# A change to a kernel

A Trainium2 kernel in raw Bass. Each change is traced through the code before it is run; then its result is given, and at the end why.

## The inputs

From the reference program:

~~~python
kernel_name = 'mk_cond_seq_d2_seqx_r8_58cd03'
~~~

The reference program's inputs, by name, type and shape:

~~~text
x: float32 [2, 512, 128]
cond_1024: float32 [2, 128]
L0_cond_ln1_g: float32 [128]
L0_cond_ln1_b: float32 [128]
L0_cond_ln2_g: float32 [128]
L0_cond_ln2_b: float32 [128]
L0_cond_ada_w: float32 [128, 768]
L0_cond_ada_b: float32 [768]
L0_cond_grid_wq: float32 [128, 128]
L0_cond_grid_wk: float32 [128, 128]
L0_cond_grid_wv: float32 [128, 128]
L0_cond_grid_wo: float32 [128, 128]
L0_cond_reg_wq: float32 [128, 128]
L0_cond_reg_wk: float32 [128, 128]
L0_cond_reg_wv: float32 [128, 128]
L0_cond_reg_wo: float32 [128, 128]
L0_cond_ent_wq: float32 [128, 128]
L0_cond_ent_wk: float32 [128, 128]
L0_cond_ent_wv: float32 [128, 128]
L0_cond_ent_wo: float32 [128, 128]
L0_cond_sem_wq: float32 [128, 128]
L0_cond_sem_wk: float32 [128, 128]
L0_cond_sem_wv: float32 [128, 128]
L0_cond_sem_wo: float32 [128, 128]
L0_cond_fus_wg: float32 [512, 4]
L0_cond_fus_bg: float32 [4]
L0_cond_fus_wo: float32 [128, 128]
L0_cond_ffn_w1: float32 [128, 512]
L0_cond_ffn_w2: float32 [512, 128]
L0_cond_ffn_w3: float32 [128, 512]
L1_cond_norm_g: float32 [128]
L1_cond_norm_b: float32 [128]
L1_cond_Wq: float32 [128, 128]
L1_cond_bq: float32 [128]
L1_cond_Wk: float32 [128, 128]
L1_cond_bk: float32 [128]
L1_cond_Wv: float32 [128, 128]
L1_cond_bv: float32 [128]
L1_cond_emb_W: float32 [128, 256]
L1_cond_emb_b: float32 [256]
L1_cond_sn_g: float32 [128]
L1_cond_sn_b: float32 [128]
L1_cond_out_W: float32 [128, 128]
L1_cond_out_b: float32 [128]
~~~

## The kernel

This version passes the check below. Parts that the changes do not touch are left out, as marked.

~~~python
from contextlib import ExitStack
import concourse.bass as bass
from concourse import mybir
F32 = mybir.dt.float32
BF16 = mybir.dt.bfloat16
ALU = mybir.AluOpType
ACT = mybir.ActivationFunctionType
AX = mybir.AxisListType
P = 128
B, S, D = 2, 512, 128
T = B * S
NT = T // P
QT = S // P
H, DH = 16, 8
G = 4
NG = H // G
F = 512
FT = F // P
SCALE = 1.0 / DH ** 0.5
TERMS = 6
DATA = TERMS * DH
HALF = P // 2
BIAS = 3 * QT
MROW = DATA + BIAS
PARTS = 3
CROWS = HALF - DATA
OUTS = 16 * 2 * 3
LOADS = 16 * 2 * 2
STEPS = 2 * B * NG
VW = 32
WARM = 15
WARM_S = 20
T_AT = (5, 7, 9, 11)
O_AT = (10, 11)
BULK = 112
HEADS = (1, 0, 3, 2)
LOC_SOFT = 4
WO_EVAC = 11
MT_EVAC = 17
C_GAIN, C_BIAS, C_NG, C_NB, C_BK, C_COND, C_ADA, C_END = 0, 3, 6, 7, 8, 9, 11, 17
A_W, A_ID, A_GW, A_HM, A_LM, A_END = (C_END + n for n in (0, 768, 896, 1152, 1280, 1304))
R_G, R_BQ, R_BV, R_OB, R_COND, R_FB, R_END = 0, 256, 384, 512, 640, 896, 900
W_WO, W_FWO, W_FWG, W_W1, W_W3, W_W2, W_QV, W_K, W_OUT, W_END = (
    0, 512, 640, 656, 1168, 1680, 2192, 2448, 2576, 2704)
def program(nc, x, pk_a, pk_b, pk_c, rows, cst_bf, stk_c, out):
    ctx = ExitStack()
    with ctx:
        def sb(name, shape, dt=F32):
            return ctx.enter_context(nc.sbuf_tensor(name, shape, dt))
        def sem(name):
            return ctx.enter_context(nc.semaphore(name))
        qk_dram = [[nc.dram_tensor(f"qk_{t}{s}", [B * NG, G, DH, TERMS, S], BF16).ap() for s in "kq"] for t in "gs"]
        x_sb = sb("x_sb", [P, NT, D])
        pa = sb("pa", [P, A_END])
        wb = sb("wb", [P, 1536])
        wc = sb("wc", [P, W_END])
        rw = sb("rw", [P, R_END])
        cb = sb("cb", [P, 6 * P], BF16)
        stk = sb("stk", [P, 4, 2, G // 2, S], BF16)
        nxb = sb("nx", [P, B, S])
        nxs = sb("nxs", [P, B, S])
        vc = sb("vc", [P, 2, B * NG, QT, G * DH])
        vb = sb("vb", [P, 4, QT, G, VW])
        prod = sb("prod", [P, 5 * NT * D])
        parts_mem = sb("parts", [P, 4, 3, B, S], BF16)
        kv = sb("kv", [P, 5, 2, NT, D])
        ql = sb("ql", [P, 2, NT, D])
        o_sb = sb("o_sb", [P, 2, QT, B * NG + 1, G * DH])
        oev = sb("oev", [P, S])
        mneg = sb("mneg", [P, 2, G * QT])
        mres = sb("mres", [P, 2, G * QT])
        mprt = sb("mprt", [P, 2, QT, G, PARTS], BF16)
        mrow = sb("mrow", [G * 3, 2, S], BF16)
        orec = sb("orec", [P, QT * G])
        mv = sb("mv", [P, 4, NT, 2])
        bst = sb("bst", [P, NT, 6])
        rstd = sb("rstd", [P, 4, NT])
        mhalf = sb("mhalf", [P, NT])
        sil = sb("sil", [P, 4, B])
        silb = sb("silb", [P, B, P])
        ada = sb("ada", [P, 6, B])
        ga = sb("ga", [P, 3, B])
        ba = sb("ba", [P, 3, B])
        gr = sb("gr", [P, B, 2 * D])
        ls = sb("ls", [P, 5 * NT * H])
        lsm = sb("lsm", [P, 2, NT * H])
        wop = sb("wop", [P, B, 4, D + 4])
        a_buf = parts_mem[:, :, :, :, :].rearrange("p a b c d -> p (a b c d)")[:, 0:8192].bitcast(F32) \
            .rearrange("p (n g s) -> p n g s", n=2, g=G)
        kvf = kv[:, :, :, :, :].rearrange("p a b c d -> p (a b c d)")
        resid = [kvf[:, S * k:S * (k + 1)] for k in range(3)]
        xh1 = kvf[:, 2048:3072].rearrange("p (t d) -> p t d", t=NT)
        pv = prod[:, :].rearrange("p (n t d) -> p n t d", n=5, t=NT)
        o_loc = pv[:, 1:4:2]
        woT_sb = oev[:, :].rearrange("p (i c) -> p i c", i=4)
        ident = pa[:, A_ID:A_ID + P]
        hmask = pa[:, A_HM:A_HM + P]
        lmask = pa[:, A_LM:A_LM + 3 * NT]
        ident_b = cb[:, 0:P]
        def ident_h(half, f):
            return cb[HALF * half:HALF * (half + 1), P * (2 + f):P * (3 + f)]
        def diag_h(half, f):
            return cb[HALF * half:HALF * (half + 1), P * (4 + f):P * (5 + f)]
        oT_sb = kvf[:, 0:2048].rearrange("p (n i c) -> p n i c", n=QT, i=4)
        xh = kvf[:, 2048:3072].rearrange("p (t d) -> p t d", t=NT)
        nT = kvf[:, 3072:4096].rearrange("p (b s) -> p b s", b=B)
        th = kvf[:, 4096:5120].rearrange("p (n s) -> p n s", n=2)
        hv = kvf[:, 5120:6144].rearrange("p (n s) -> p n s", n=2)
        q_sb = kvf[:, 6144:7168].rearrange("p (t d) -> p t d", t=NT)
        v_sb = kvf[:, 7168:8192].rearrange("p (t d) -> p t d", t=NT)
        ctx_sb = kvf[:, 8192:8448].rearrange("p (b d) -> p b d", b=B)
        kx = kvf[:, 8448:9472].rearrange("p (b s) -> p b s", b=B)
        u_sb = a_buf.rearrange("p n g s -> p (n g s)").rearrange("p (f b s) -> p f b s", f=FT, b=B)
        kt_sb = prod[:, 0:1024].rearrange("p (t d) -> p t d", t=NT)
        qT_sb = prod[:, 1024:2048].rearrange("p (b s) -> p b s", b=B)
        hT = prod[:, 2048:3072].rearrange("p (b s) -> p b s", b=B)
        t4 = prod[:, 3072:4096].rearrange("p (b s) -> p b s", b=B)
        xgb = prod[:, 4096:5120].rearrange("p (t d) -> p t d", t=NT)
        small = ql[:, 0].rearrange("p t d -> p (t d)")
        gate = small[:, 0:32].rearrange("p (k j c) -> p k j c", k=NT // 2, j=2)
        gate_r = small[:, 32:48].rearrange("p (k n j) -> p k n j", k=NT // 2, n=2)
        gate_3 = small[:, 48:80].rearrange("p (k j c) -> p k j c", k=NT // 2, j=2)
        qmx = small[:, 96:224].rearrange("p (b c) -> p b c", b=B)
        qsm = small[:, 224:352].rearrange("p (b c) -> p b c", b=B)
        ksm = small[:, 352:368].rearrange("p (b c) -> p b c", b=B)
        cgb = small[:, 368:624].rearrange("p (b d) -> p b d", b=B)
        cgh = small[:, 624:880].rearrange("p (b d) -> p b d", b=B)
        OUT_BANKS = ((0, 1, 7), (2, 3, 4), (0, 1, 6), (0, 1, 7))
        OW = D + 4
        LAST = ((0, 1, 7), (2, 3, 4))
        ps = ctx.enter_context(nc.psum_tensor("ps", [P, 8, 512], F32))
        def bank(i):
            return ps[:, i, :]
        names = """warm_in warmed x0_in x1_in pa_in pg_in wqk_in wb_in wo_in wc_in rg_in rw_in cb_in cst_in grid0_out sem0_out
          grid1_out sem1_out kv_moved out_done dve_chain act_chain gp_chain tanh_c siluT silb_ready ada_mm gr_mm ga_ready gr_ready var1 rstd1 xh1_ready xT1
          nx_ready nxs_ready qk_mm part1 resid1 part2 part3 tok_mm tok_act ones_set
          primed s_ready s_max split_step m_split mt_ready mt_evac st_ready st_free a_free o_evac ot_ready o_norm o_rec
          loc_scores loc_max loc_soft loc_exp loc_sum loc_inv loc_out
          woT woT_sb fold_mm fold_sb oT oT_sb p_mm logits gate_exp x1_step
          var2 rstd2 xh2_ready xT2 nx2 h_mm h_tanh h_v u_ready y_mm x2_done
          var3 rstd3 xh3_ready xT3 nx3 qv_mm k_mm q_max qv_ready q_exp k_max k_exp kt_mm kt_sb ctx_mm ctx_sb qT qT_sb
          yl_mm var4 rstd4 xh4_ready xT4 h4 h4_tanh u4 z_mm o_ready gb_ready""".split()
        sm = {n: sem(n) for n in names}
        load_done = [sem(f"load_done{u}") for u in range(4)]
        v_done = [sem(f"v_done{u}") for u in range(4)]
        m_done = [[sem(f"m_done{u}_{p}") for p in range(2)] for u in range(4)]
        def chainer(eng, s):
            count = [0]
            def link(ins):
                count[0] += 1
                ins.then_inc(s, 1)
                eng.wait_ge(s, count[0])
            return link
        block = ctx.enter_context(nc.Block())
        qk_out = [[sm["grid0_out"], sm["grid1_out"]], [sm["sem0_out"], sm["sem1_out"]]]
        @block.sync
        def _(sp):
            xs = x.rearrange("b (t p) d -> b p t d", p=P)
            sp.dma_start(x_sb[:, 0:QT, :], xs[0]).then_inc(sm["x0_in"], 16)
            sp.dma_start(pa[:, 0:A_GW], pk_a[:, 0:A_GW]).then_inc(sm["pa_in"], 16)
            sp.dma_start(wb[:, 0:512], pk_b[:, 0:512]).then_inc(sm["wqk_in"], 16)
            sp.dma_start(x_sb[:, QT:NT, :], xs[1]).then_inc(sm["x1_in"], 16)
            sp.dma_start(wb[:, 512:1536], pk_b[:, 512:1536]).then_inc(sm["wb_in"], 16)
            sp.dma_start(cb[:, :], cst_bf).then_inc(sm["cb_in"], 16)
            sp.dma_start(pa[:, A_GW:A_END], pk_a[:, A_GW:A_END]).then_inc(sm["pg_in"], 16)
            sp.dma_start(rw[:, R_G:R_BQ], rows[:, R_G:R_BQ]).then_inc(sm["rg_in"], 16)
            stk_r = stk[:, :, :, :, :].rearrange("r a b c d -> r (a b c d)")
            for half in range(2):
                sp.dma_start(stk_r[HALF * half + DATA:HALF * (half + 1), :], stk_c).then_inc(sm["cst_in"], 16)
            def parts_out(i):
                b, n = i // 4, i % 4
                ty, side = n // 2, n % 2
                dst = qk_dram[ty][side].rearrange("(b g) h d j q -> b (g h d) j q", b=B)[b]
                runs = ((5, 1, 0), (3, 2, 0), (0, 3, 0)) if side else ((0, 3, 0), (3, 2, 1), (5, 1, 2))
                for k, (j0, c, first) in enumerate(runs):
                    sp.wait_ge(sm[f"part{k + 1}"], i + 1)
                    src = parts_mem[:, n, first:first + (c if side else 1), b, :]
                    sp.dma_start(dst[:, j0:j0 + c, :], src if side else src.broadcast_to([P, c, S])) \
                        .then_inc(qk_out[ty][b], 16)
            def load(u, bg):
                for side in range(2):
                    src = qk_dram[u % 2][side].rearrange("n (p s) d j q -> n s (d j) p q", s=2)
                    for half in range(2):
                        sp.dma_start(stk[HALF * half:HALF * half + DATA, u, side, :, :], src[bg, half]) \
                            .then_inc(load_done[u], 16)
            def max_rows(step):
                u = step % 4
                sp.wait_ge(sm["mt_evac"], step + 1)
                for h in HEADS:
                    at = HALF * (h % 2) + MROW
                    sp.dma_start(stk[at:at + PARTS, u, 1, h // 2, :],
                                 mrow[PARTS * h:PARTS * (h + 1), u % 2, :]).then_inc(m_done[u][h // 2], 16)
            def neighbours():
                sp.wait_ge(sm["tok_act"], 3 * NT)
                for slot, to, at, edge, tile_to, tile_at in ((0, 1, 0, 0, 1, 0), (2, 0, 1, P - 1, 0, 1)):
                    far = P - 1 - edge
                    end = (NT - 1) * (edge > 0)
                    for dst, src in ((kv[to:to + BULK, slot], kv[at:at + BULK, 1]),
                                     (kv[to + BULK:to + P - 1, slot], kv[at + BULK:at + P - 1, 1]),
                                     (kv[edge:edge + 1, slot, :, tile_to:tile_to + NT - 1],
                                      kv[far:far + 1, 1, :, tile_at:tile_at + NT - 1]),
                                     (kv[edge:edge + 1, slot, :, end], kv[edge:edge + 1, 1, :, end])):
                        sp.dma_start(dst, src).then_inc(sm["kv_moved"], 16)
# ... lines 204 to 236 left out
            def inv_std(k, eps, t0, t1, var, ready):
                gp.wait_ge(*var)
                link(gp.tensor_scalar(rstd[:, k, t0:t1], mv[:, k, t0:t1, 1], eps, None, ALU.add))
                gp.tensor_tensor(rstd[:, k, t0:t1], rstd[:, k, t0:t1], mhalf[:, t0:t1], ALU.pow).then_inc(ready, 1)
# ... lines 241 to 253 left out
            def spread_v(n):
                u, bg = n % 4, n // 2
                gp.tensor_copy(vb[:, u, :, :, 0:DH].rearrange("p k h c -> p k h c"),
                               vc[:, u % 2, bg].rearrange("p k (h c) -> p k h c", h=G)).then_inc(v_done[u], 1)
# ... lines 258 to 279 left out
            def local_products(n0, n1):
                for n in range(n0, n1):
                    ins = gp.tensor_tensor(pv[:, n], kv[:, n, 0], ql[:, 0 if n < 3 else 1], ALU.mult)
                link(ins)
            def local_halve(n0, n1, w):
                g = slice(n0 * NT * H, n1 * NT * H)
                link(gp.tensor_tensor(pg[:, g, 0:w], pg[:, g, 0:w], pg[:, g, w:2 * w], ALU.add))
            def local_weights(n):
                w = ls[:, n * NT * H:(n + 1) * NT * H].unsqueeze(2).broadcast_to([P, NT * H, DH])
                link(gp.tensor_tensor(pv[:, n].rearrange("p t (h d) -> p (t h) d", d=DH),
                                      kv[:, n, 1].rearrange("p t (h d) -> p (t h) d", d=DH), w, ALU.mult))
# ... lines 291 to 350 left out
        def max_evac(act, step, par):
            act.wait_ge(sm["mt_ready"], step + 1)
            act.activation(mrow[:, par, :], bank(7)[0:3 * G, 0:S // 2].bitcast(BF16), ACT.Copy).then_inc(sm["mt_evac"], 1)
        @block.scalar
        def _(act):
# ... lines 356 to 359 left out
            def nx1(b):
                act.wait_ge(sm["xT1"], b + 1)
                act.activation(nxb[:, b, :], bank(b), ACT.Identity, scale=ga[:, 0, b:b + 1],
                               bias=ba[:, 0, b:b + 1]).then_inc(sm["nx_ready"], 1)
# ... lines 364 to 387 left out
            for j in range(NT, 3 * NT):
# ... lines 389 to 393 left out
                else:
                    act.activation(kv[:, 4, :, j - 2 * NT, :], src[:, 0:256].rearrange("p (a d) -> p a d", a=2), ACT.Copy) \
                        .then_inc(sm["tok_act"], 1)
                if j == WO_EVAC:
                    act.wait_ge(sm["woT"], 1)
                    act.activation(woT_sb, bank(7).rearrange("p (i c) -> p i c", i=4), ACT.Copy).then_inc(sm["woT_sb"], 1)
                if j == MT_EVAC:
                    max_evac(act, 0, 0)
            def o_evac(n):
                act.wait_ge(sm["a_free"], 4 * n + 2)
                act.wait_ge(sm["ot_ready"], n + 1)
                act.activation(oev[:, :], bank(6), ACT.Copy).then_inc(sm["o_evac"], 1)
            def step(n):
                for kt in range(QT):
                    act.wait_ge(sm["a_free"], 4 * n + kt + 1)
                    for p in range(2):
                        act.wait_ge(sm["st_ready"], 8 * n + 2 * kt + p + 1)
                        act.activation(a_buf[:, kt % 2, 2 * p:2 * p + 2, :], ps[:, 2 + 2 * p:4 + 2 * p, :], ACT.Exp) \
                            .then_inc(sm["st_free"], 1)
                        if kt == 0 and p == 1:
                            o_evac(n)
                        if kt == 1 and p == 0 and n + 1 < STEPS:
                            max_evac(act, n + 1, (n + 1) % 2)
                    if n == LOC_SOFT + 2 and kt == 0:
                        act.wait_ge(sm["loc_soft"], 1)
                        act.activation(ls[:, :], ls[:, :], ACT.Exp).then_inc(sm["loc_exp"], 1)
                    if n == STEPS - 1 and kt == 3:
                        gate_exp(0)
            def gate_exp(k):
                act.wait_ge(sm["logits"], k + 1)
                act.activation(gate[:, k], gate[:, k], ACT.Exp).then_inc(sm["gate_exp"], 1)
# ... lines 425 to 430 left out
            def nx2(b):
                act.wait_ge(sm["xT2"], b + 1)
                act.activation(nT[:, b, :], bank((5, 0)[b]), ACT.Identity, scale=ga[:, 1, b:b + 1],
                               bias=ba[:, 1, b:b + 1]).then_inc(sm["nx2"], 1)
            def h_tanh(b, f):
                n = FT * b + f
                act.wait_ge(sm["h_mm"], 2 * n + 1)
                if n >= 2:
                    act.wait_ge(sm["h_v"], n - 1)
                act.activation(th[:, n % 2], bank(2 + 2 * (n % 2)), ACT.Tanh, scale=0.5).then_inc(sm["h_tanh"], 1)
            def nx3(b):
                act.wait_ge(sm["xT3"], b + 1)
                act.activation(nT[:, b, :], bank(LAST[b][0]), ACT.Identity, scale=pa[:, C_NG:C_NG + 1],
                               bias=pa[:, C_NB:C_NB + 1]).then_inc(sm["nx3"], 1)
            def k_exp(b):
                act.wait_ge(sm["k_max"], b + 1)
                act.activation(kx[:, b, :], bank(LAST[b][2]), ACT.Exp, bias=ksm[:, b, 2:3],
                               accum_out=ksm[:, b, 3:4]).then_inc(sm["k_exp"], 1)
            def q_exp(b):
                act.wait_ge(sm["q_max"], b + 1)
                qb = q_sb[:, QT * b:QT * (b + 1), :]
                act.activation(qb, qb, ACT.Exp).then_inc(sm["q_exp"], 1)
            def k_copy(b):
                act.wait_ge(sm["kt_mm"], b + 1)
                act.activation(kt_sb[:, QT * b:QT * (b + 1), :], bank(LAST[b][2]).rearrange("p (t d) -> p t d", t=QT),
                               ACT.Copy).then_inc(sm["kt_sb"], 1)
            def q_copy(b):
                act.wait_ge(sm["qT"], b + 1)
                act.activation(qT_sb[:, b, :], bank(LAST[b][0]), ACT.Copy).then_inc(sm["qT_sb"], 1)
            def h4(b):
                act.wait_ge(sm["xT4"], b + 1)
                act.activation(hT[:, b, :], bank(LAST[b][0]), ACT.Identity, scale=ga[:, 2, b:b + 1],
                               bias=ba[:, 2, b:b + 1]).then_inc(sm["h4"], 1)
                act.wait_ge(sm["h4"], b + 1)
                act.activation(t4[:, b, :], hT[:, b, :], ACT.Tanh, scale=0.5).then_inc(sm["h4_tanh"], 1)
            def o_copy(t):
                act.wait_ge(sm["oT"], t + 1)
                act.activation(oT_sb[:, t % QT], bank(5 + t % 2 * 2).rearrange("p (i c) -> p i c", i=4), ACT.Copy) \
                    .then_inc(sm["oT_sb"], 1)
            gate_exp(1)
            o_copy(4)
            o_copy(5)
            o_copy(6)
            o_copy(7)
            nx2(0)
            gate_exp(2)
            h_tanh(0, 0)
            h_tanh(0, 1)
            gate_exp(3)
            h_tanh(0, 2)
            h_tanh(0, 3)
            nx2(1)
            h_tanh(1, 0)
            h_tanh(1, 1)
            nx3(0)
            h_tanh(1, 2)
            h_tanh(1, 3)
            k_exp(0)
            k_copy(0)
            q_exp(0)
            q_copy(0)
            nx3(1)
            k_exp(1)
            k_copy(1)
            h4(0)
            q_exp(1)
            q_copy(1)
            h4(1)
        @block.vector
        def _(dve):
            link = chainer(dve, sm["dve_chain"])
            def normalise(k, t, dst, src):
                return dve.tensor_scalar(dst, src, mv[:, k, t, 0:1], rstd[:, k, t:t + 1], ALU.subtract, ALU.mult)
            dve.memset(parts_mem[:, 0, 0, 0, :], 0.0).then_inc(sm["warm_in"], 1)
            def stats1(b):
                dve.wait_ge(sm[f"x{b}_in"], 16)
                for t in range(QT * b, QT * (b + 1)):
                    ins = dve.bn_stats(bst[:, t, :], x_sb[:, t, :])
                link(ins)
                for t in range(QT * b, QT * (b + 1)):
                    ins = dve.bn_aggr(mv[:, 0, t, :], bst[:, t, :])
                ins.then_inc(sm["var1"], 1)
            stats1(0)
            dve.wait_ge(sm["tanh_c"], 1)
            link(dve.scalar_tensor_tensor(sil[:, 1, :], sil[:, 0, :], 1.0, pa[:, C_COND:C_COND + B], ALU.add, ALU.mult))
            dve.tensor_scalar(sil[:, 2, :], sil[:, 1, :], 0.5, None, ALU.mult).then_inc(sm["siluT"], 1)
            dve.wait_ge(sm["var1"], 1)
            dve.wait_ge(sm["rstd1"], 1)
            for t in range(QT):
                normalise(0, t, xh1[:, t, :], x_sb[:, t, :]).then_inc(sm["xh1_ready"], 1)
            dve.wait_ge(sm["ada_mm"], 1)
            link(dve.tensor_tensor(ada[:, :, :], bank(2)[:, 0:12].rearrange("p (j b) -> p j b", b=B),
                                   pa[:, C_ADA:C_ADA + 6].unsqueeze(2).broadcast_to([P, 6, B]), ALU.add))
            sc = ada[:, 0:3, :]
            dve.scalar_tensor_tensor(ga[:, :, :], sc, 1.0,
                                     pa[:, C_GAIN:C_GAIN + 3].unsqueeze(2).broadcast_to([P, 3, B]), ALU.add, ALU.mult)
            link(dve.scalar_tensor_tensor(ba[:, :, :], sc, 1.0,
                                          pa[:, C_BIAS:C_BIAS + 3].unsqueeze(2).broadcast_to([P, 3, B]), ALU.add, ALU.mult))
            dve.tensor_tensor(ba[:, :, :], ba[:, :, :], ada[:, 3:6, :], ALU.add).then_inc(sm["ga_ready"], 1)
            stats1(1)
            for i in range(9):
                if i < 8:
                    b, n = i // 4, i % 4
                    dve.wait_ge(sm["part1"], i + 1)
                    if i >= 3:
                        dve.wait_ge(sm["part3"], i - 2)
                    dve.scalar_tensor_tensor(resid[i % 3], bank(4 + n), SCALE if n % 2 else 1.0, parts_mem[:, n, 0, b, :],
                                             ALU.mult, ALU.subtract).then_inc(sm["resid1"], 1)
                if i >= 1:
                    b, n = (i - 1) // 4, (i - 1) % 4
                    dve.wait_ge(sm["resid1"], i)
                    dve.wait_ge(sm["part2"], i)
                    dve.tensor_tensor(parts_mem[:, n, 2, b, :], resid[(i - 1) % 3], parts_mem[:, n, 1, b, :], ALU.subtract) \
                        .then_inc(sm["part3"], 1)
            def row_max(step, r):
                if r == 0 and step >= 2:
                    dve.wait_ge(sm["m_split"], step - 1)
                dve.wait_ge(sm["s_ready"], 16 * step + r + 1)
                dve.tensor_reduce(mneg[:, step % 2, r:r + 1], bank(r % 2), AX.X, ALU.max, negate=True) \
                    .then_inc(sm["s_max"], 1)
            def o_inv(n):
                t7 = bank(7).rearrange("p (n c) -> p n c", c=VW)
                dve.wait_ge(sm["ot_ready"], n + 2)
                dve.reciprocal(orec[:, :].unsqueeze(2), t7[:, :, DH:DH + 1]).then_inc(sm["o_rec"], 1)
            def o_norm(n, ty, slot):
                t4d = bank(7).rearrange("p (q h c) -> p q h c", q=QT, c=VW)
                dve.wait_ge(sm["o_rec"], n + 1)
                dst = o_sb[:, ty, :, slot, :].rearrange("p q (h d) -> p q h d", d=DH)
                inv = orec[:, :].rearrange("p (q h) -> p q h", q=QT).unsqueeze(3).broadcast_to([P, QT, G, DH])
                dve.tensor_tensor(dst, t4d[:, :, :, 0:DH], inv, ALU.mult).then_inc(sm["o_norm"], 1)
            def fold(k):
                i, n, bk = ((0, 3, 6), (3, 1, 7))[k // 3]
                src = bank(bk)[:, 0:n * (D + 4)].rearrange("p (i c) -> p i c", i=n)
                b = k % 3
                if k == 0:
                    dve.wait_ge(sm["fold_mm"], 1)
                if b < B:
                    dve.tensor_tensor(wop[:, b, i:i + n, 0:D], src[:, :, 0:D],
                                      gr[:, b:b + 1, 0:D].broadcast_to([P, n, D]), ALU.mult)
                else:
                    ins = dve.tensor_copy(wop[:, :, i:i + n, D:D + 4],
                                          src[:, :, D:D + 4].unsqueeze(1).broadcast_to([P, B, n, 4]))
                if k == 5:
                    ins.then_inc(sm["fold_sb"], 1)
                    dve.wait_ge(sm["fold_sb"], 1)
                    dve.memset(bank(6), 1.0).then_inc(sm["primed"], 1)
            def gate_rows():
                dve.wait_ge(sm["gr_mm"], 1)
                dve.wait_ge(sm["rg_in"], 16)
                link(dve.tensor_tensor(gr[:, :, :], bank(6).rearrange("p (b c) -> p b c", b=B),
                                       rw[:, R_G:R_G + 256].unsqueeze(1).broadcast_to([P, B, 256]), ALU.add))
                dve.tensor_scalar(gr[:, :, D:2 * D], gr[:, :, D:2 * D], 0.5, None, ALU.mult).then_inc(sm["gr_ready"], 1)
            for step in range(2):
                for r in range(4 * G):
                    row_max(step, r)
                    if step == 0 and r == 1:
                        gate_rows()
                    if step == 1 and 4 <= r < 10:
                        fold(r - 4)
            def step_max(n):
                ahead = n + 2 < STEPS
                for r in range(4 * G):
                    if ahead:
                        row_max(n + 2, r)
                    if r == 8:
                        o_inv(n)
                    if r == 9:
                        o_norm(n, (n + 1) % 2, (n + 1) // 2)
                    if n == LOC_SOFT and r == 3:
                        dve.wait_ge(sm["loc_scores"], 1)
                        link(dve.tensor_tensor(lsm[:, :, :], l5[:, 0:4:3, :], l5[:, 1:5:3, :], ALU.max))
                        dve.tensor_tensor(lsm[:, 0, :], lsm[:, 0, :], l5[:, 2, :], ALU.max).then_inc(sm["loc_max"], 1)
                    if n == LOC_SOFT + 5 and r == 3:
                        dve.wait_ge(sm["loc_sum"], 1)
                        dve.reciprocal(lsm[:, :, :], lsm[:, :, :]).then_inc(sm["loc_inv"], 1)
                    if n == STEPS - 2 and r in T_AT:
                        t = T_AT.index(r)
                        dve.wait_ge(sm["oT"], t + 1)
                        dve.tensor_copy(oT_sb[:, t], bank(t % 2).rearrange("p (i c) -> p i c", i=4)) \
                            .then_inc(sm["oT_sb"], 1)
            def gate_logits(k):
                g, g3 = gate[:, k], gate_3[:, k]
                b0, _, b3 = OUT_BANKS[k]
                dve.wait_ge(sm["p_mm"], 2 * (k + 1))
                first3 = ps[:, b0:b0 + 2, 0:3 * OW].rearrange("p j (i c) -> p j c i", i=3)
                fourth = bank(b3)[:, 0:2 * OW].rearrange("p (j c) -> p j c", j=2)
                dve.tensor_reduce(g, first3[:, :, D:OW, :], AX.X, ALU.add)
                link(dve.tensor_tensor(g3, fourth[:, :, D:OW], rw[:, R_FB:R_FB + 4].unsqueeze(1).broadcast_to([P, 2, 4]),
                                       ALU.add))
                link(dve.tensor_tensor(g, g, g3, ALU.add))
                link(dve.tensor_reduce(gate_r[:, k, 0], g, AX.X, ALU.max))
                dve.tensor_tensor(g, g, gate_r[:, k, 0].unsqueeze(2).broadcast_to([P, 2, 4]), ALU.subtract) \
                    .then_inc(sm["logits"], 1)
            def x1_pair(k):
                g = gate[:, k]
                dve.wait_ge(sm["gate_exp"], k + 1)
                link(dve.tensor_reduce(gate_r[:, k, 1], g, AX.X, ALU.add))
                link(dve.reciprocal(gate_r[:, k, 1], gate_r[:, k, 1]))
                link(dve.tensor_tensor(g, g, gate_r[:, k, 1].unsqueeze(2).broadcast_to([P, 2, 4]), ALU.mult))
                for m in range(8):
                    j, i = m % 2, m // 2
                    t = 2 * k + j
                    if m >= 2:
                        dve.wait_ge(sm["x1_step"], 8 * k + m - 1)
                    src = bank(OUT_BANKS[k][j])[:, OW * i:OW * i + D] if i < 3 else \
                        bank(OUT_BANKS[k][2])[:, OW * j:OW * j + D]
                    dve.scalar_tensor_tensor(x_sb[:, t, :], src, g[:, j, i:i + 1], x_sb[:, t, :], ALU.mult, ALU.add) \
                        .then_inc(sm["x1_step"], 1)
            def norm_stats(k, b, src, ready, done=0):
                for t in range(done, QT):
                    ins = dve.bn_stats(bst[:, QT * b + t, :], src[:, t, :])
                link(ins)
                for t in range(QT):
                    ins = dve.bn_aggr(mv[:, k, QT * b + t, :], bst[:, QT * b + t, :])
                ins.then_inc(ready, 1)
            def xhat(k, b, src, var, inv, ready):
                dve.wait_ge(inv, b + 1)
                dve.wait_ge(var, b + 1)
                for t in range(QT):
                    normalise(k, QT * b + t, xh[:, QT * b + t, :], src[:, t, :]).then_inc(ready, 1)
            def tiles(b):
                return x_sb[:, QT * b:QT * (b + 1), :]
            def early_stats2(b):
                dve.wait_ge(sm["x1_step"], 16 * b + 8)
                for t in range(2):
                    dve.bn_stats(bst[:, QT * b + t, :], tiles(b)[:, t, :])
            def stats2(b):
                dve.wait_ge(sm["x1_step"], 16 * (b + 1))
                norm_stats(1, b, tiles(b), sm["var2"], done=2)
            def xh2(b):
                xhat(1, b, tiles(b), sm["var2"], sm["rstd2"], sm["xh2_ready"])
            l5 = ls[:, :].rearrange("p (n c) -> p n c", n=5)
            for n in range(STEPS):
                step_max(n)
            def ffn(b, f):
                n = FT * b + f
                dve.wait_ge(sm["h_tanh"], n + 1)
                dve.scalar_tensor_tensor(hv[:, n % 2], th[:, n % 2], 1.0, bank(2 + 2 * (n % 2)), ALU.add, ALU.mult) \
                    .then_inc(sm["h_v"], 1)
                dve.wait_ge(sm["h_v"], n + 1)
                dve.wait_ge(sm["h_mm"], 2 * n + 2)
                dve.tensor_tensor(u_sb[:, f, b, :], hv[:, n % 2], bank(3 + 2 * (n % 2)), ALU.mult).then_inc(sm["u_ready"], 1)
            def x2(b):
                dve.wait_ge(sm["y_mm"], b + 1)
                hb = xh[:, QT * b:QT * (b + 1), :]
                link(dve.tensor_tensor(hb, bank(6).rearrange("p (t d) -> p t d", t=QT),
                                       gr[:, b:b + 1, D:2 * D].broadcast_to([P, QT, D]), ALU.mult))
                dve.tensor_tensor(tiles(b), tiles(b), hb, ALU.add).then_inc(sm["x2_done"], 1)
                dve.wait_ge(sm["x2_done"], b + 1)
                norm_stats(2, b, tiles(b), sm["var3"])
            def xh3(b):
                xhat(2, b, tiles(b), sm["var3"], sm["rstd3"], sm["xh3_ready"])
            def k_max(b):
                k = ksm[:, b, :]
                dve.wait_ge(sm["k_mm"], b + 1)
                link(dve.tensor_reduce(k[:, 0:1], bank(LAST[b][2]), AX.X, ALU.max))
                link(dve.tensor_tensor(k[:, 1:2], k[:, 0:1], pa[:, C_BK:C_BK + 1], ALU.add))
                dve.tensor_tensor(k[:, 2:3], pa[:, C_BK:C_BK + 1], k[:, 1:2], ALU.subtract).then_inc(sm["k_max"], 1)
            def heads(b):
                return q_sb[:, QT * b:QT * (b + 1), :].rearrange("p t (h d) -> p (t h) d", d=DH)
            def q_max(b):
                dve.wait_ge(sm["qv_mm"], b + 1)
                x0 = LAST[b][0]
                qv = ps[:, x0:x0 + 2, :].rearrange("p n (t c) -> p (n t) c", t=2)
                link(dve.tensor_tensor(q_sb[:, QT * b:QT * (b + 1), :], qv[:, :, 0:D],
                                       rw[:, R_BQ:R_BQ + P].unsqueeze(1).broadcast_to([P, QT, D]), ALU.add))
                link(dve.tensor_reduce(qmx[:, b, :], heads(b), AX.X, ALU.max))
                dve.tensor_tensor(heads(b), heads(b), qmx[:, b, :].unsqueeze(2).broadcast_to([P, QT * H, DH]), ALU.subtract) \
                    .then_inc(sm["q_max"], 1)
                dve.tensor_tensor(v_sb[:, QT * b:QT * (b + 1), :], qv[:, :, D:2 * D],
                                  rw[:, R_BV:R_BV + P].unsqueeze(1).broadcast_to([P, QT, D]), ALU.add) \
                    .then_inc(sm["qv_ready"], 1)
            def q_sums(b):
                dve.wait_ge(sm["q_exp"], b + 1)
                link(dve.tensor_reduce(qsm[:, b, :], heads(b), AX.X, ALU.add))
                link(dve.reciprocal(qsm[:, b, :], qsm[:, b, :]))
            def context(b):
                dve.wait_ge(sm["k_exp"], b + 1)
                link(dve.reciprocal(ksm[:, b, 4:5], ksm[:, b, 3:4]))
                dve.wait_ge(sm["ctx_mm"], b + 1)
                dve.scalar_tensor_tensor(ctx_sb[:, b, :], bank(LAST[b][1])[:, 0:D], ksm[:, b, 4:5], hmask,
                                         ALU.mult, ALU.mult).then_inc(sm["ctx_sb"], 1)
            def stats4(b):
                dve.wait_ge(sm["yl_mm"], b + 1)
                yb = xh[:, QT * b:QT * (b + 1), :]
                link(dve.tensor_tensor(yb.rearrange("p t (h d) -> p (t h) d", d=DH),
                                       bank(LAST[b][2]).rearrange("p (g d) -> p g d", d=DH),
                                       qsm[:, b, :].unsqueeze(2).broadcast_to([P, QT * H, DH]), ALU.mult))
                norm_stats(3, b, yb, sm["var4"])
            def xh4(b):
                xhat(3, b, xh[:, QT * b:QT * (b + 1), :], sm["var4"], sm["rstd4"], sm["xh4_ready"])
            def silu4(b):
                dve.wait_ge(sm["h4_tanh"], b + 1)
                dve.scalar_tensor_tensor(t4[:, b, :], t4[:, b, :], 1.0, hT[:, b, :], ALU.add, ALU.mult) \
                    .then_inc(sm["u4"], 1)
            def result(b):
                dve.wait_ge(sm["gb_ready"], b + 1)
                for half in range(2):
                    t = slice(QT * b + 2 * half, QT * b + 2 * half + 2)
                    dve.wait_ge(sm["z_mm"], 2 * b + half + 1)
                    z = bank(LAST[b][1 - half])[:, 0:2 * D].rearrange("p (t d) -> p t d", t=2)
                    ins = dve.tensor_tensor(xh[:, t, :], z, cgh[:, b:b + 1, :].broadcast_to([P, 2, D]), ALU.mult)
                link(ins)
                for half in range(2):
                    t = slice(QT * b + 2 * half, QT * b + 2 * half + 2)
                    dve.tensor_tensor(x_sb[:, t, :], xh[:, t, :], xgb[:, t, :], ALU.add).then_inc(sm["o_ready"], 1)
# ... lines 737 to 781 left out
        def _(pe):
# ... lines 783 to 794 left out
            def transposes(bk, src, dst, ready, base):
                for t in range(QT):
                    pe.wait_ge(ready, base + t + 1)
                    ins = pe.transpose(bank(bk)[:, P * t:P * (t + 1)], src[:, base + t, :], ident)
                ins.then_inc(dst, 1)
            transposes(0, xh1, sm["xT1"], sm["xh1_ready"], 0)
            def gate_row_product():
                pe.wait_ge(sm["pg_in"], 16)
                pe.wait_ge(sm["silb_ready"], 1)
                pe.wait_ge(sm["resid1"], 7)
                for b in range(B):
                    ins = pe.matmul(bank(6)[:, 256 * b:256 * (b + 1)], silb[:, b, :], pa[:, A_GW:A_GW + 256],
                                    start=True, stop=True)
                ins.then_inc(sm["gr_mm"], 1)
            def qk_product(i):
                b, n = i // 4, i % 4
                pe.wait_ge(sm["nx_ready"], b + 1)
                if i >= 4:
                    pe.wait_ge(sm["resid1"], i - 3)
                pe.matmul(bank(4 + n), wb[:, P * n:P * (n + 1)], nxb[:, b, :], start=True, stop=True).then_inc(sm["qk_mm"], 1)
            def token_product(j, halves=(0, 1)):
                dst = bank(2 + j % 4)
                if halves[0] == 0:
                    if j == 0:
                        pe.wait_ge(sm["ga_ready"], 1)
                    elif 2 <= j < 4:
                        pe.wait_ge(sm["resid1"], 3 + j)
                    elif j >= 4:
                        done = j - 3
                        pe.wait_ge(sm["tok_act"], 2 * min(done, NT) + max(done - NT, 0))
                b, q = j % NT // QT, j % QT
                side, c = (nxb, 512 * (1 + j // NT)) if j < 2 * NT else (nxs, 1280)
                for half in halves:
                    ins = pe.matmul(dst[:, 256 * half:256 * (half + 1)], side[:, b, P * q:P * (q + 1)],
                                    wb[:, c + 256 * half:c + 256 * (half + 1)], start=True, stop=True)
                if halves[-1] == 1 or j >= 2 * NT:
                    ins.then_inc(sm["tok_mm"], 1)
            def token_unit(k):
                if k < 24:
                    token_product(4 + k // 2, (k % 2,))
                else:
                    token_product(k - 8, (0,))
            pe.wait_ge(sm["wqk_in"], 16)
            for i in range(4):
                qk_product(i)
            transposes(1, xh1, sm["xT1"], sm["xh1_ready"], QT)
            pe.wait_ge(sm["wb_in"], 16)
            for j in range(2):
                token_product(j)
            for i in range(4, 8):
                qk_product(i)
            for j in range(2, 4):
                token_product(j)
            gate_row_product()
            def keep_warm(bk, n):
                for _ in range(n):
                    pe.matmul(bank(bk)[:, 0:2 * P], ident_b, cb[:, 0:2 * P], start=True, stop=True)
            def wo_transposes():
                pe.wait_ge(sm["wo_in"], 16)
                for i in range(4):
                    ins = pe.transpose(bank(7)[:, P * i:P * (i + 1)], wc[:, W_WO + P * i:W_WO + P * (i + 1)], ident)
                ins.then_inc(sm["woT"], 1)
            def fold():
                pe.wait_ge(sm["woT_sb"], 1)
                pe.wait_ge(sm["gr_ready"], 1)
                for i in range(4):
                    dst = bank(6 + i // 3)[:, (D + 4) * (i % 3):(D + 4) * (i % 3 + 1)]
                    pe.matmul(dst[:, 0:D], woT_sb[:, i, :], wc[:, W_FWO:W_FWO + D], start=True, stop=True)
                    ins = pe.matmul(dst[:, D:D + 4], woT_sb[:, i, :], wc[:, W_FWG + 4 * i:W_FWG + 4 * (i + 1)],
                                    start=True, stop=True)
                ins.then_inc(sm["fold_mm"], 1)
            def score(step, r):
                u, half, q, pair = step % 4, r % 2, r // G, r % G // 2
                at = HALF * half
                dst = bank(r % 2)
                if 16 * step + r >= 2:
                    pe.wait_ge(sm["s_max"], 16 * step + r - 1)
                ins = pe.matmul(dst, stk[at:at + MROW, u, 1, pair, P * q:P * (q + 1)], stk[at:at + MROW, u, 0, pair, :],
                                start=True, stop=u % 2 == 1)
                if u % 2 == 1:
                    ins.then_inc(sm["s_ready"], 1)
            def score_diag(step, r, f):
                half, q = r % 2, r // G
                if step % 2 == 0:
                    ins = pe.matmul(bank(r % 2)[:, P * q:P * (q + 1)], ident_h(half, f), diag_h(half, f),
                                    start=False, stop=f == 1)
                    if f == 1:
                        ins.then_inc(sm["s_ready"], 1)
            def score_t(step, kt, h):
                u, half, pair = step % 4, h % 2, h // 2
                at = HALF * half
                if half == 1:
                    pe.wait_ge(sm["st_free"], 8 * step + 2 * kt + pair + 1)
                ins = pe.matmul(bank(2 + h), stk[at:at + MROW + PARTS, u, 0, pair, P * kt:P * (kt + 1)],
                                stk[at:at + MROW + PARTS, u, 1, pair, :], start=True, stop=u % 2 == 1)
                if u % 2 == 1 and half == 0:
                    ins.then_inc(sm["st_ready"], 1)
            def score_t_diag(step, kt, h, f):
                half = h % 2
                if step % 2 == 0:
                    ins = pe.matmul(bank(2 + h)[:, P * kt:P * (kt + 1)], ident_h(half, f), diag_h(half, f),
                                    start=False, stop=f == 1)
                    if half == 0 and f == 1:
                        ins.then_inc(sm["st_ready"], 1)
            def weighted(step, kt, half):
                u = step % 4
                if half == 0:
                    pe.wait_ge(sm["st_free"], 2 + 8 * step + 2 * kt + 2)
                    if kt == 0:
                        pe.wait_ge(v_done[u], step // 4 + 1)
                        pe.wait_ge(sm["o_evac"], step + 1)
                q = slice(S // 2 * half, S // 2 * (half + 1))
                for h in range(G):
                    ins = pe.matmul(bank(6)[VW * h:VW * (h + 1), q], vb[:, u, kt, h, :],
                                    a_buf[:, kt % 2, h, q], start=kt == 0 and half == 0, stop=kt == QT - 1 and half == 1)
                if half == 1:
                    ins.then_inc(sm["a_free"], 1)
            def o_back(n):
                if n + 1 < STEPS:
                    pe.wait_ge(sm["mt_evac"], n + 2)
                else:
                    pe.wait_ge(sm["o_norm"], n)
                pe.wait_ge(sm["o_evac"], n + 1)
                for q in range(QT):
                    ins = pe.transpose(bank(7)[:, P * q:P * (q + 1)], oev[:, P * q:P * (q + 1)], ident)
                ins.then_inc(sm["ot_ready"], 1)
            def max_t(step):
                pe.wait_ge(sm["m_split"], step + 1)
                if step >= 2:
                    pe.wait_ge(sm["o_norm"], step - 1)
                elif step == 1:
                    pe.wait_ge(sm["mt_evac"], 1)
                for q in range(QT):
                    ins = pe.transpose(bank(7)[0:PARTS * G, HALF * q:HALF * (q + 1)].bitcast(BF16),
                                       mprt[:, step % 2, q].rearrange("p h c -> p (h c)"), ident_b)
                ins.then_inc(sm["mt_ready"], 1)
            pe.wait_ge(sm["cb_in"], 16)
            keep_warm(0, WARM_S)
            pe.wait_ge(sm["cst_in"], 32)
            pe.wait_ge(sm["nxs_ready"], 2)
            for step in range(2):
                pe.wait_ge(load_done[step], LOADS)
                for r in range(4 * G):
                    score(step, r)
                    for f in range(2):
                        score_diag(step, r, f)
                    token_unit(16 * step + r)
                    if step == 0 and r == 12:
                        wo_transposes()
                    if step == 1 and r == 1:
                        fold()
                    if step == 1 and r == 10:
                        pe.wait_ge(sm["fold_sb"], 1)
                        max_t(0)
            pe.wait_ge(sm["tok_act"], 4 * NT)
            for h in HEADS:
                if h % 2 == 1:
                    pe.wait_ge(m_done[0][h // 2], 32)
                score_t(0, 0, h)
                for f in range(2):
                    score_t_diag(0, 0, h, f)
            def out_t(t):
                b, q = t // QT, t % QT
                if t == 0:
                    pe.wait_ge(sm["loc_out"], 1)
                    pe.wait_ge(sm["s_max"], 16 * STEPS)
                elif t == QT:
                    pe.wait_ge(sm["o_norm"], STEPS + 1)
                elif t not in (1, QT + 1):
                    pe.wait_ge(sm["oT_sb"], t - 1)
                def tile(ty):
                    first = b * NG + 1
                    return o_sb[:, ty, q, first:first + NG, :].rearrange("p g c -> p (g c)")
                srcs = [tile(0), o_loc[:, 0, t, :], o_loc[:, 1, t, :], tile(1)]
                for i, src in enumerate(srcs):
                    ins = pe.transpose(bank((t % 2, 5 + t % 2 * 2)[b])[:, P * i:P * (i + 1)], src, ident)
                ins.then_inc(sm["oT"], 1)
            def out_product(t):
                k, j = t // 2, t % 2
                pe.wait_ge(sm["oT_sb"], (QT, QT, NT, NT)[k])
                if k == 0:
                    pe.wait_ge(sm["o_norm"], STEPS)
                elif k >= 2:
                    pe.wait_ge(sm["x1_step"], 8 if k == 2 else 24)
                    pe.wait_ge(sm["o_evac"], STEPS + 1)
                for i in range(4):
                    bk, c = (OUT_BANKS[k][j], OW * i) if i < 3 else (OUT_BANKS[k][2], OW * j)
                    ins = pe.matmul(bank(bk)[:, c:c + OW], oT_sb[:, t % QT, i, :], wop[:, t // QT, i, :],
                                    start=True, stop=True)
                ins.then_inc(sm["p_mm"], 1)
            def score_pair(n, kt, j):
                s, t = (n + 2, 4 * kt + j), (n, kt + 1, HEADS[j])
                if kt == QT - 1:
                    t = (n + 1, 0, HEADS[j])
                    if n + 1 < STEPS and j % 2 == 0:
                        pe.wait_ge(m_done[(n + 1) % 4][j // 2], 32 * ((n + 1) // 4 + 1))
                ahead, more = n + 2 < STEPS, t[0] < STEPS
                if ahead:
                    score(*s)
                if more:
                    score_t(*t)
                for f in range(2):
                    if ahead:
                        score_diag(*s, f)
                    if more:
                        score_t_diag(*t, f)
                r = 4 * kt + j
                if n == STEPS - 2 and r in T_AT:
                    out_t(T_AT.index(r))
                elif n == STEPS - 1 and r in O_AT:
                    out_product(O_AT.index(r))
            def step(n):
                for kt in range(QT):
                    if kt == 0 and n + 2 < STEPS:
                        pe.wait_ge(load_done[(n + 2) % 4], LOADS * ((n + 2) // 4 + 1))
                    score_pair(n, kt, 0)
                    score_pair(n, kt, 1)
                    weighted(n, kt, 0)
                    score_pair(n, kt, 2)
                    score_pair(n, kt, 3)
                    weighted(n, kt, 1)
                    if kt == 0 and n + 1 < STEPS:
                        max_t(n + 1)
                    if kt == 1:
                        o_back(n)
            for n in range(STEPS):
                step(n)
            def h_products(b, f):
                n = FT * b + f
                pe.wait_ge(sm["nx2"], b + 1)
                if n >= 2:
                    pe.wait_ge(sm["u_ready"], n - 1)
                for k, w in enumerate((W_W1, W_W3)):
                    pe.matmul(bank(2 + 2 * (n % 2) + k), wc[:, w + P * f:w + P * (f + 1)], nT[:, b, :],
                              start=True, stop=True).then_inc(sm["h_mm"], 1)
            def ffn_out(b, f):
                pe.wait_ge(sm["u_ready"], FT * b + f + 1)
                if b > 0 and f == 0:
                    pe.wait_ge(sm["x2_done"], b)
                for t in range(QT):
                    ins = pe.matmul(bank(6)[:, P * t:P * (t + 1)], u_sb[:, f, b, P * t:P * (t + 1)],
                                    wc[:, W_W2 + P * f:W_W2 + P * (f + 1)], start=f == 0 and t == 0,
                                    stop=f == FT - 1 and t == QT - 1)
                if f == FT - 1:
                    ins.then_inc(sm["y_mm"], 1)
            def kqv(b):
                x0, x1, x2 = LAST[b]
                pe.wait_ge(sm["nx3"], b + 1)
                pe.wait_ge(sm["nx2"], B)
                pe.matmul(bank(x2), wc[:, W_K:W_K + D], nT[:, b, :], start=True, stop=True).then_inc(sm["k_mm"], 1)
                for t in range(QT):
                    ins = pe.matmul(ps[:, x0 + t // 2, 256 * (t % 2):256 * (t % 2 + 1)], nT[:, b, P * t:P * (t + 1)],
                                    wc[:, W_QV:W_QV + 256], start=True, stop=True)
                ins.then_inc(sm["qv_mm"], 1)
            def k_back(b):
                pe.wait_ge(sm["k_exp"], b + 1)
                for t in range(QT):
                    ins = pe.transpose(bank(LAST[b][2])[:, P * t:P * (t + 1)], kx[:, b, P * t:P * (t + 1)], ident)
                ins.then_inc(sm["kt_mm"], 1)
            def q_back(b):
                pe.wait_ge(sm["q_exp"], b + 1)
                pe.wait_ge(sm["qv_ready"], b + 1)
                for t in range(QT):
                    ins = pe.transpose(bank(LAST[b][0])[:, P * t:P * (t + 1)], q_sb[:, QT * b + t, :], ident)
                ins.then_inc(sm["qT"], 1)
            def context(b):
                pe.wait_ge(sm["kt_sb"], b + 1)
                pe.wait_ge(sm["qv_ready"], b + 1)
                for t in range(QT):
                    ins = pe.matmul(bank(LAST[b][1])[:, 0:D], kt_sb[:, QT * b + t, :], v_sb[:, QT * b + t, :],
                                    start=t == 0, stop=t == QT - 1)
                ins.then_inc(sm["ctx_mm"], 1)
            def linear_out(b):
                pe.wait_ge(sm["ctx_sb"], b + 1)
                pe.wait_ge(sm["qT_sb"], b + 1)
                for t in range(QT):
                    ins = pe.matmul(bank(LAST[b][2])[:, P * t:P * (t + 1)], qT_sb[:, b, P * t:P * (t + 1)], ctx_sb[:, b, :],
                                    start=True, stop=True)
                ins.then_inc(sm["yl_mm"], 1)
            def last_product(b):
                pe.wait_ge(sm["u4"], b + 1)
                for half in range(2):
                    for j in range(2):
                        t = 2 * half + j
                        ins = pe.matmul(bank(LAST[b][1 - half])[:, P * j:P * (j + 1)], t4[:, b, P * t:P * (t + 1)],
                                        wc[:, W_OUT:W_OUT + D], start=True, stop=True)
                    ins.then_inc(sm["z_mm"], 1)
            def xT2(b):
                pe.wait_ge(sm["oT_sb"], NT)
                transposes((5, 0)[b], xh, sm["xT2"], sm["xh2_ready"], QT * b)
            def xT3(b):
                transposes(LAST[b][0], xh, sm["xT3"], sm["xh3_ready"], QT * b)
            def xT4(b):
                transposes(LAST[b][0], xh, sm["xT4"], sm["xh4_ready"], QT * b)
# ... lines 1089 to 1181 left out
def kernel(**inputs):
# ... lines 1183 to 1189 left out
    def block(w, j):
        return w[..., P * j:P * (j + 1)]
# ... lines 1192 to 1210 left out
    args = [nc.dram_tensor(k, v.shape, mybir.dt.from_np(v.dtype), kind="ExternalInput").ap() for k, v in arrays.items()]
    args.append(nc.dram_tensor("out", (B, S, D), F32, kind="ExternalOutput").ap())
# ... lines 1213 to 1216 left out
~~~

## The check

Each version is built for the chip and then run in the instruction-level simulator with its race detector on. The run must end, and the outputs must be finite and agree with the reference within bounds. A version can fail by a data race, a semaphore race, a deadlock, NaN or inf, wrong values, a read of memory that it has not written, or a refusal by the build. The simulator fills memory that was never written with NaN and refuses most reads of bytes that still belong to an earlier tile.

## Change 1, to the kernel above

~~~diff
--- before.py
+++ after.py
@@ -35,8 +35,8 @@
 BULK = 112
 HEADS = (1, 0, 3, 2)
 LOC_SOFT = 4
-WO_EVAC = 11
-MT_EVAC = 17
+WO_EVAC = 10
+MT_EVAC = 16
 C_GAIN, C_BIAS, C_NG, C_NB, C_BK, C_COND, C_ADA, C_END = 0, 3, 6, 7, 8, 9, 11, 17
 A_W, A_ID, A_GW, A_HM, A_LM, A_END = (C_END + n for n in (0, 768, 896, 1152, 1280, 1304))
 R_G, R_BQ, R_BV, R_OB, R_COND, R_FB, R_END = 0, 256, 384, 512, 640, 896, 900
@@ -585,8 +585,8 @@
                     row_max(step, r)
                     if step == 0 and r == 1:
                         gate_rows()
-                    if step == 1 and 4 <= r < 10:
-                        fold(r - 4)
+                    if step == 1 and 2 <= r < 8:
+                        fold(r - 2)
             def step_max(n):
                 ahead = n + 2 < STEPS
                 for r in range(4 * G):
@@ -943,7 +943,7 @@
                         wo_transposes()
                     if step == 1 and r == 1:
                         fold()
-                    if step == 1 and r == 10:
+                    if step == 1 and r == 8:
                         pe.wait_ge(sm["fold_sb"], 1)
                         max_t(0)
             pe.wait_ge(sm["tok_act"], 4 * NT)
~~~

### Trace

1. Hunks in order.
   - `WO_EVAC` 11→10: ScalarE's copy of bank 7 into `woT_sb` (`oev`), `woT` → `woT_sb`, follows token 10.
   - `MT_EVAC` 17→16: `max_evac(act, 0, 0)`, bank 7 → `mrow[:, 0]`, `mt_ready` → `mt_evac`, follows token 16.
   - VectorE `fold(0..5)` moves from step 1, r = 4..9 to r = 2..7: banks 6 and 7, `wop`, `gr`, `fold_mm`, `fold_sb`, `primed`.
   - TensorE's wait on `fold_sb` and `max_t(0)` move from step 1, r = 10 to r = 8: bank 7, `m_split`, `mt_ready`.

2. `WO_EVAC`: can ScalarE block at j = 10 before TensorE reaches `wo_transposes()`? `token_unit(k)` with k < 24 does `token_product(4 + k // 2, (k % 2,))`, so token 10 takes k = 12 and 13, and `tok_mm` counts it at k = 13. The transposes are issued at step 0, r = 12, after `token_unit(12)`. The half of token 10 there needs `done` = 7, so `tok_act` >= 14, meaning tokens 0 to 6 evacuated. ScalarE's `tok_act` increment for j = 10 stands before the `woT` wait. Nothing TensorE needs to reach the transposes comes after that wait, which leaves no cycle.

3. Does the earlier copy disturb `oev` or bank 7? The copy still waits `woT` >= 1, incremented by the last transpose. TensorE's `fold()` waits `woT_sb` >= 1 before it writes bank 7 columns, so the ScalarE read and TensorE write cannot meet. `oev` is next written by `o_evac(0)`, after the ScalarE token loop and behind `ot_ready`; the first increment of that semaphore is in left-out code, untouched by the diff.

4. VectorE `fold(0)` at r = 2: are its inputs there? `row_max(1, 2)` precedes it, then `fold_mm` >= 1. TensorE issues `fold()` at step 1, r = 1, after `token_unit(17)`, and needs `woT_sb` and `gr_ready`. `gate_rows()` ran at step 0, r = 1 on VectorE, and `gr_ready` is its last increment. TensorE reaches r = 1 needing `s_max` >= 16 + 1 - 1 = 16, which VectorE supplies at (0, 15). `row_max(1, 2)` needs `s_ready` 19, issued after `fold()` and needing only `s_max` 17. VectorE therefore waits at r = 2 for products already queued. The `fold_mm` increment is on the last matmul, covering both banks, as matmuls complete in program order per the Trainium skill's TensorE page.

5. Middle and last trips: k = 3 (r = 5) reads bank 7; k = 5 (r = 7) increments `fold_sb`. It then waits for that increment and runs `dve.memset(bank(6), 1.0)`. Bank 6's latest readers, `gate_rows` and k = 0..2, are earlier VectorE instructions, and its last writer was TensorE's `fold()`. No printed TensorE write to bank 6 comes before `weighted`, which waits `o_evac`. `primed` has its consumer left out.

6. TensorE's wait at r = 8: does it need something only it can issue later? By then it has issued `score(1, 8)`, which needed `s_max` >= 23, i.e. `row_max(1, 6)`. VectorE's `row_max(1, 7)` needs `s_ready` 24, already issued by `score(1, 7)`. Then `fold(5)` runs and `fold_sb` reaches 1. The old pairing, r = 9 against r = 10, had the same one-trip gap.

7. `max_t(0)` also waits `m_split` >= 1. All 16 maxima of step 0 are complete by `s_max` 23. The split code is partly left out; nothing printed ties its first split to the later step 1 trips.

8. `MT_EVAC` 16: token 16 is `token_unit(24)` at step 1, r = 8, printed before `max_t(0)`. Its bank needs `done` = 13, `tok_act` >= 16 + 5 = 21. ScalarE increments for j = 16 (reaching 25), then waits `mt_ready` >= 1, which follows on TensorE. Would anyone need 26 first? The printed `neighbours` wait is 24, and TensorE's 32 stands after the step loop. No printed cycle.

9. Bank 7 and `mrow` after that: `max_t(1)` waits `mt_evac` >= 1; `max_rows(0)` waits `mt_evac` >= 1 before reading `mrow[:, 0]`, and later reuse of that parity is gated by the unchanged waits. Could `max_t(0)` meet VectorE's bank 7 reads (k = 3..5)? Its `fold_sb` wait rules that out, VectorE being a strict FIFO.

10. The moves shift in step: token 16 with r = 8, fold's end at r = 7. The riskiest access is `max_t(0)` writing bank 7 two trips earlier, closed by `pe.wait_ge(sm["fold_sb"], 1)`. The residual doubt is a left-out GpSimd wait before `m_split`. The forecast is a pass.

Verdict before the run: it passes the check (chance of passing: 91 in 100).

### Result

The version passed the check. It also gave the right result on a Trainium2 chip.

## Why change 1 passed

A near version deadlocked:

~~~text
DeadlockException: Deadlock detected!
simulate(): machine quiescent with 26 timeline(s) still parked — deadlock:
  core 0 I-1288: parked on SemWait { wait: SyncWait { sync_type: semaphore, id: 145, ant_name: Some("s_ready"), wait_mode: sem_ge_imm, wait_value: Some(26), wait_reg: None }, receive_overhead_ns: 7 }
  core 0 I-131: parked on SemWait { wait: SyncWait { sync_type: semaphore, id: 150, ant_name: Some("mt_evac"), wait_mode: sem_ge_imm, wait_value: Some(1), wait_reg: None }, receive_overhead_ns: 0 }
[cut]
~~~

From that version to this one:

~~~diff
--- before.py
+++ after.py
@@ -586,6 +586,6 @@
                     if step == 0 and r == 1:
                         gate_rows()
-                    if step == 1 and 4 <= r < 10:
-                        fold(r - 4)
+                    if step == 1 and 2 <= r < 8:
+                        fold(r - 2)
             def step_max(n):
                 ahead = n + 2 < STEPS
~~~

The riskiest edit moves TensorE's wait on `fold_sb` to step 1, r = 8. That wait stalls the queue which must later issue `score(1, 9)`, so VectorE has to finish `fold(5)` without it.

`if step == 1 and 2 <= r < 8:` puts `fold(5)` at r = 7, after `row_max(1, 7)`, which needs `s_ready` 16 + 7 + 1 = 24. `score(1, 7)` supplies that before TensorE waits.

The near version kept `4 <= r < 10`, so `fold(5)` followed `row_max(1, 9)`, which needs 26. TensorE, standing at r = 8, had issued scores for 25 only. The message shows an instruction parked on `s_ready` 26, exactly that wait. The one parked on `mt_evac` 1 is likely `max_rows(0)`: without `max_t(0)` there is no `mt_ready` and no evacuation.

The deciding rule comes from the code: the fold that raises `fold_sb` must need no score issued after the wait on it. The two versions differ in these VectorE lines alone, which ties the message to them. Bank 7 stays safe because `fold_sb` rises on the last fold copy, which reads it, before `max_t(0)` writes it. The chip run was also right.

The trace in hindsight. Step 6 decided it: `score(1, 8)` needs `s_max` 23, `row_max(1, 7)` needs `s_ready` 24, and both are met before the `fold_sb` wait. The counts in steps 2, 4 and 8 also recount: `tok_act` 14, `s_ready` 19, `tok_act` 21 and 25. Steps 3, 5 and 7 lean partly on left-out code (the first `ot_ready` increment, the user of `primed`, the split before `m_split`). The pass settles the doubt about a left-out wait before `m_split` for this version.

To carry over. When a wait is moved earlier inside a loop on one engine, count the last semaphore value that engine has supplied by then and check that the work raising the awaited semaphore needs no more, moving that work in the same edit if it does.
